# Zero-fill of the layer-0 edge-value buffer on the Pool engine: rows covered and place in the setup order

A Trainium2 kernel in raw Bass, reviewed for correctness before it was run.

## The reference

~~~python
import numpy as np
import jax
import jax.numpy as jnp
def _softmax(x, axis=-1):
    return jax.nn.softmax(x, axis=axis)
def _gelu(x):
    return jax.nn.gelu(x, approximate=True)
def _silu(x):
    return jax.nn.silu(x)
def _sigmoid(x):
    return jax.nn.sigmoid(x)
def _layernorm(x, axis=-1, eps=1e-05):
    m = jnp.mean(x, axis=axis, keepdims=True)
    v = jnp.var(x, axis=axis, keepdims=True)
    return (x - m) / jnp.sqrt(v + eps)
def _scatter_add(tgt, idx, src, axis=0):
    return tgt.at[idx].add(src)
def _segment_sum(src, seg, n):
    return jax.ops.segment_sum(src, seg, n)
kernel_name = 'mk_adaln_d2_jaxref_r8_912b45'
def setup_inputs(seed: int=0):
    np.random.seed(seed)
    _w = jnp.asarray
    def _L0_attn_setup():
        import jax, jax.numpy as jnp
        import numpy as np
        def _rope_tables(T, d):
            half = d // 2
            i = jnp.arange(half, dtype=jnp.float32)
            theta = 10000.0 ** (-2.0 * i / d)
            m = jnp.arange(T, dtype=jnp.float32)[:, None]
            ang = m * theta[None, :]
            return (jnp.cos(ang), jnp.sin(ang))
        def _rotate(v, cos, sin):
            B, T, d = v.shape
            half = d // 2
            v2 = v.reshape(B, T, half, 2)
            even, odd = (v2[..., 0], v2[..., 1])
            c = cos[None, :, :]
            s = sin[None, :, :]
            new_even = even * c - odd * s
            new_odd = even * s + odd * c
            return jnp.stack([new_even, new_odd], axis=-1).reshape(B, T, d)
        key = jax.random.key(seed)
        k1, k2, k3, k4 = jax.random.split(key, 4)
        B, T, d = (4, 256, 128)
        x = jax.random.normal(k1, (B, T, d), dtype=jnp.float32)
        scale = 0.02
        Wq = jax.random.normal(k2, (d, d), dtype=jnp.float32) * scale
        Wk = jax.random.normal(k3, (d, d), dtype=jnp.float32) * scale
        Wv = jax.random.normal(k4, (d, d), dtype=jnp.float32) * scale
        return {'x': x, 'Wq': Wq, 'Wk': Wk, 'Wv': Wv}
    _L0_attn_in = _L0_attn_setup()
    def _L0_ffn_setup():
        import jax, jax.numpy as jnp
        import numpy as np
        BLOCK = 16
        _GRID = jnp.array([0.0, 0.5, 1.0, 1.5, 2.0, 3.0, 4.0, 6.0], dtype=jnp.float32)
        _MID = jnp.array([0.25, 0.75, 1.25, 1.75, 2.5, 3.5, 5.0], dtype=jnp.float32)
        def fp4_quant_dequant(x):
            shape = x.shape
            xb = x.reshape(shape[:-1] + (shape[-1] // BLOCK, BLOCK))
            scale = jnp.max(jnp.abs(xb), axis=-1, keepdims=True) / 6.0
            scale = jnp.maximum(scale, jnp.float32(1e-12))
            xn = xb / scale
            idx = jnp.searchsorted(_MID, jnp.abs(xn))
            q = _GRID[idx] * jnp.sign(xn) * scale
            return q.reshape(shape)
        def fp4_linear(x, w):
            xq = fp4_quant_dequant(x)
            wq = fp4_quant_dequant(w)
            return jnp.einsum('bsk,nk->bsn', xq, wq)
        key = jax.random.key(seed)
        k1, k2, k3, k4 = jax.random.split(key, 4)
        H, I = (128, 352)
        x = jax.random.normal(k1, (4, 512, H), dtype=jnp.float32)
        w_gate = jax.random.normal(k2, (I, H), dtype=jnp.float32) * 0.02
        w_up = jax.random.normal(k3, (I, H), dtype=jnp.float32) * 0.02
        w_down = jax.random.normal(k4, (H, I), dtype=jnp.float32) * 0.02
        return {'x': x, 'w_gate': w_gate, 'w_up': w_up, 'w_down': w_down}
    _L0_ffn_in = _L0_ffn_setup()
    _L0_c = _w((lambda *s: np.random.randn(*s).astype(np.float32) * 0.05)(2, 128))
    _L0_wmod = _w((lambda *s: np.random.randn(*s).astype(np.float32) * 0.05)(128, 6 * 128) * 128 ** (-0.5))
    def _L1_attn_setup():
        import jax, jax.numpy as jnp
        import numpy as np
        D_MODEL = 128
        SCALE = float(np.sqrt(D_MODEL))
        key = jax.random.key(seed)
        k1, k2, k3 = jax.random.split(key, 3)
        input_data = jax.random.normal(k1, (4, 256, D_MODEL), dtype=jnp.float32)
        qk = jax.random.normal(k2, (D_MODEL, D_MODEL), dtype=jnp.float32) / SCALE
        ov = jax.random.normal(k3, (D_MODEL, D_MODEL), dtype=jnp.float32) / SCALE
        return {'input_data': input_data, 'qk': qk, 'ov': ov}
    _L1_attn_in = _L1_attn_setup()
    def _L1_ffn_setup():
        import jax, jax.numpy as jnp
        import numpy as np
        H = 128
        I = 64
        E = 8
        K = 2
        SI = I * 2
        B, S = (2, 128)
        def _mlp(x, gw, uw, dw):
            return jax.nn.silu(x @ gw.T) * (x @ uw.T) @ dw.T
        key = jax.random.key(seed)
        ks = jax.random.split(key, 9)
        s = 0.02
        return {'x': jax.random.normal(ks[0], (B, S, H), jnp.float32), 'gate_w': jax.random.normal(ks[1], (E, H), jnp.float32) * s, 'lb_bias': jnp.zeros((E,), jnp.float32), 'expert_gate_w': jax.random.normal(ks[2], (E, I, H), jnp.float32) * s, 'expert_up_w': jax.random.normal(ks[3], (E, I, H), jnp.float32) * s, 'expert_down_w': jax.random.normal(ks[4], (E, H, I), jnp.float32) * s, 'shared_gate_w': jax.random.normal(ks[5], (SI, H), jnp.float32) * s, 'shared_up_w': jax.random.normal(ks[6], (SI, H), jnp.float32) * s, 'shared_down_w': jax.random.normal(ks[7], (H, SI), jnp.float32) * s}
    _L1_ffn_in = _L1_ffn_setup()
    _L1_c = _w((lambda *s: np.random.randn(*s).astype(np.float32) * 0.05)(2, 128))
    _L1_wmod = _w((lambda *s: np.random.randn(*s).astype(np.float32) * 0.05)(128, 6 * 128) * 128 ** (-0.5))
    _d = {'L0_attn_x': _L0_attn_in['x'], 'L0_attn_Wq': _L0_attn_in['Wq'], 'L0_attn_Wk': _L0_attn_in['Wk'], 'L0_attn_Wv': _L0_attn_in['Wv'], 'L0_ffn_w_gate': _L0_ffn_in['w_gate'], 'L0_ffn_w_up': _L0_ffn_in['w_up'], 'L0_ffn_w_down': _L0_ffn_in['w_down'], 'L0_c': _L0_c, 'L0_wmod': _L0_wmod, 'L1_attn_qk': _L1_attn_in['qk'], 'L1_attn_ov': _L1_attn_in['ov'], 'L1_ffn_gate_w': _L1_ffn_in['gate_w'], 'L1_ffn_lb_bias': _L1_ffn_in['lb_bias'], 'L1_ffn_expert_gate_w': _L1_ffn_in['expert_gate_w'], 'L1_ffn_expert_up_w': _L1_ffn_in['expert_up_w'], 'L1_ffn_expert_down_w': _L1_ffn_in['expert_down_w'], 'L1_ffn_shared_gate_w': _L1_ffn_in['shared_gate_w'], 'L1_ffn_shared_up_w': _L1_ffn_in['shared_up_w'], 'L1_ffn_shared_down_w': _L1_ffn_in['shared_down_w'], 'L1_c': _L1_c, 'L1_wmod': _L1_wmod}
    _x0 = _d['L0_attn_x']
    _d['L0_attn_x'] = jax.random.normal(jax.random.fold_in(jax.random.key(seed), 1), (2, 2048, 128), dtype=_x0.dtype)
    del _x0
    return _d
def reference(L0_attn_x, L0_attn_Wq, L0_attn_Wk, L0_attn_Wv, L0_ffn_w_gate, L0_ffn_w_up, L0_ffn_w_down, L0_c, L0_wmod, L1_attn_qk, L1_attn_ov, L1_ffn_gate_w, L1_ffn_lb_bias, L1_ffn_expert_gate_w, L1_ffn_expert_up_w, L1_ffn_expert_down_w, L1_ffn_shared_gate_w, L1_ffn_shared_up_w, L1_ffn_shared_down_w, L1_c, L1_wmod):
    def _L0_attn_ref(x, Wq, Wk, Wv):
        import jax, jax.numpy as jnp
        import numpy as np
        def _rope_tables(T, d):
            half = d // 2
            i = jnp.arange(half, dtype=jnp.float32)
            theta = 10000.0 ** (-2.0 * i / d)
            m = jnp.arange(T, dtype=jnp.float32)[:, None]
            ang = m * theta[None, :]
            return (jnp.cos(ang), jnp.sin(ang))
        def _rotate(v, cos, sin):
            B, T, d = v.shape
            half = d // 2
            v2 = v.reshape(B, T, half, 2)
            even, odd = (v2[..., 0], v2[..., 1])
            c = cos[None, :, :]
            s = sin[None, :, :]
            new_even = even * c - odd * s
            new_odd = even * s + odd * c
            return jnp.stack([new_even, new_odd], axis=-1).reshape(B, T, d)
        B, T, d = x.shape
        cos, sin = _rope_tables(T, d)
        Q = jnp.einsum('btd,ed->bte', x, Wq)
        K = jnp.einsum('btd,ed->bte', x, Wk)
        V = jnp.einsum('btd,ed->bte', x, Wv)
        Qr = _rotate(Q, cos, sin)
        Kr = _rotate(K, cos, sin)
        scores = jnp.einsum('bqd,bkd->bqk', Qr, Kr) / jnp.sqrt(jnp.float32(d))
        mask = jnp.tril(jnp.ones((T, T), dtype=bool), k=1)
        scores = jnp.where(mask[None, :, :], scores, -jnp.inf)
        attn = jax.nn.softmax(scores, axis=-1)
        out = jnp.einsum('bqk,bkd->bqd', attn, V)
        return out
    def _L0_ffn_ref(x, w_gate, w_up, w_down):
        import jax, jax.numpy as jnp
        import numpy as np
        BLOCK = 16
        _GRID = jnp.array([0.0, 0.5, 1.0, 1.5, 2.0, 3.0, 4.0, 6.0], dtype=jnp.float32)
        _MID = jnp.array([0.25, 0.75, 1.25, 1.75, 2.5, 3.5, 5.0], dtype=jnp.float32)
        def fp4_quant_dequant(x):
            shape = x.shape
            xb = x.reshape(shape[:-1] + (shape[-1] // BLOCK, BLOCK))
            scale = jnp.max(jnp.abs(xb), axis=-1, keepdims=True) / 6.0
            scale = jnp.maximum(scale, jnp.float32(1e-12))
            xn = xb / scale
            idx = jnp.searchsorted(_MID, jnp.abs(xn))
            q = _GRID[idx] * jnp.sign(xn) * scale
            return q.reshape(shape)
        def fp4_linear(x, w):
            xq = fp4_quant_dequant(x)
            wq = fp4_quant_dequant(w)
            return jnp.einsum('bsk,nk->bsn', xq, wq)
        gate = fp4_linear(x, w_gate)
        y = fp4_linear(x, w_up)
        h = jax.nn.silu(gate) * y
        return fp4_linear(h, w_down)
    def _L1_attn_ref(input_data, qk, ov):
        import jax, jax.numpy as jnp
        import numpy as np
        D_MODEL = 128
        SCALE = float(np.sqrt(D_MODEL))
        S = input_data.shape[1]
        scores = jnp.einsum('bsd,de,bte->bst', input_data, qk, input_data) / SCALE
        causal = jnp.tril(jnp.ones((S, S), dtype=bool))
        scores = jnp.where(causal, scores, -jnp.inf)
        attn = jax.nn.softmax(scores, axis=-1)
        return jnp.einsum('bst,btd,de->bse', attn, input_data, ov)
    def _L1_ffn_ref(x, gate_w, lb_bias, expert_gate_w, expert_up_w, expert_down_w, shared_gate_w, shared_up_w, shared_down_w):
        import jax, jax.numpy as jnp
        import numpy as np
        H = 128
        I = 64
        E = 8
        K = 2
        SI = I * 2
        B, S = (2, 128)
        def _mlp(x, gw, uw, dw):
            return jax.nn.silu(x @ gw.T) * (x @ uw.T) @ dw.T
        b, s, h = x.shape
        xf = x.reshape(-1, h)
        logits = xf @ gate_w.T + lb_bias
        scores = jax.nn.sigmoid(logits.astype(jnp.float32))
        topw, topi = jax.lax.top_k(scores, K)
        topw = (topw / (topw.sum(-1, keepdims=True) + 1e-08)).astype(x.dtype)
        out = jnp.zeros_like(xf)
        for e in range(E):
            m = topi == e
            sel = m.any(axis=-1)
            cnt = m.sum()
            wmean = (topw * m).sum() / jnp.maximum(cnt, 1).astype(topw.dtype)
            y = _mlp(xf, expert_gate_w[e], expert_up_w[e], expert_down_w[e])
            out = out + jnp.where(sel[:, None], y * wmean, jnp.zeros((), x.dtype))
        out = out.reshape(b, s, h)
        out = out + _mlp(x, shared_gate_w, shared_up_w, shared_down_w)
        return out
    x = L0_attn_x
    mod = (_silu(L0_c) @ L0_wmod).reshape(L0_c.shape[0], 6, 1, -1)
    sa, ca, ga, sb, cb, gb = (mod[:, 0], mod[:, 1], mod[:, 2], mod[:, 3], mod[:, 4], mod[:, 5])
    ga = (2 * (ga >= 0) - 1) * jnp.maximum(jnp.abs(ga), 0.25)
    gb = (2 * (gb >= 0) - 1) * jnp.maximum(jnp.abs(gb), 0.25)
    h = _layernorm(x, axis=-1) * (1 + ca) + sa
    x = x + ga * _L0_attn_ref(h, L0_attn_Wq, L0_attn_Wk, L0_attn_Wv)
    h = _layernorm(x, axis=-1) * (1 + cb) + sb
    x = x + gb * _L0_ffn_ref(h, L0_ffn_w_gate, L0_ffn_w_up, L0_ffn_w_down)
    mod = (_silu(L1_c) @ L1_wmod).reshape(L1_c.shape[0], 6, 1, -1)
    sa, ca, ga, sb, cb, gb = (mod[:, 0], mod[:, 1], mod[:, 2], mod[:, 3], mod[:, 4], mod[:, 5])
    ga = (2 * (ga >= 0) - 1) * jnp.maximum(jnp.abs(ga), 0.25)
    gb = (2 * (gb >= 0) - 1) * jnp.maximum(jnp.abs(gb), 0.25)
    h = _layernorm(x, axis=-1) * (1 + ca) + sa
    x = x + ga * _L1_attn_ref(h, L1_attn_qk, L1_attn_ov)
    h = _layernorm(x, axis=-1) * (1 + cb) + sb
    x = x + gb * _L1_ffn_ref(h, L1_ffn_gate_w, L1_ffn_lb_bias, L1_ffn_expert_gate_w, L1_ffn_expert_up_w, L1_ffn_expert_down_w, L1_ffn_shared_gate_w, L1_ffn_shared_up_w, L1_ffn_shared_down_w)
    return x
_drawn_inputs = setup_inputs
def setup_inputs(seed=0):
    import zlib
    import numpy as np
    out = dict(_drawn_inputs(seed))
    spreads = {'L1_ffn_lb_bias': (0.0, 0.8)}
    factors = {'L0_attn_Wq': 8.0,
     'L0_attn_Wk': 8.0,
     'L0_attn_Wv': 8.0,
     'L0_ffn_w_gate': 8.0,
     'L0_ffn_w_up': 8.0,
     'L0_ffn_w_down': 8.0,
     'L0_c': 8.0,
     'L0_wmod': 8.0,
     'L1_ffn_gate_w': 8.0,
     'L1_ffn_expert_gate_w': 8.0,
     'L1_ffn_expert_up_w': 8.0,
     'L1_ffn_expert_down_w': 8.0,
     'L1_ffn_shared_gate_w': 8.0,
     'L1_ffn_shared_up_w': 8.0,
     'L1_ffn_shared_down_w': 8.0}
    for name, (base, spread) in spreads.items():
        noise = np.random.default_rng([zlib.crc32(name.encode()), seed]).standard_normal(out[name].shape)
        drawn = base * np.exp(spread * noise) if base else spread * noise
        out[name] = jnp.asarray(drawn.astype(out[name].dtype))
    for name, factor in factors.items():
        out[name] = (out[name] * factor).astype(out[name].dtype)
    return out
~~~

## The kernel before

This version failed with a data race:

~~~text
RaceCondition: Serialization hazard (Pool instruction with Q7 core 6 writing SBUF partitions 96-111 then Pool instruction with Q7 core 0 writing SBUF partitions 96-111): the earlier instruction is Pool instruction #11 and engine Pool is only synchronized with Pool instructions through #7 when the current instruction issues; two Q7 cores both reading, or both writing, the same 16 SBUF partitions at the same time can corrupt data and hang the Pool engine (seen on trn2 hardware). Make the Pool engine wait for the earlier instruction's completion before it issues the current one.
Earlier instruction:
I-121 :  PL Memset out=[dt.float32@ones_set:[[128, 128], [1, 128]]] mode=Const constant=1065353216  update:S[zeroed]++1
Current instruction:
I-122 :  PL Memset out=[dt.float32@moe_raw_set+184320:[[1920, 32], [1, 1032]]] mode=Const constant=0  update:S[edge_zeroed]++1
~~~

Parts that the change does not touch are left out, as marked.

~~~python
from contextlib import ExitStack
import concourse.bass as bass
import numpy as np
from concourse import mybir
P = 128
BATCH, SEQ, D = 2, 2048, 128
TILES = SEQ // P
GROUP = 4
GROUPS = TILES // GROUP
BANK = 512
INNER = 352
BLOCK = 16
EXPERTS, EI, SI = 8, 64, 128
PAIRS = EXPERTS // 2
UNITS = PAIRS + 1
K_TILES = -(-INNER // P)
K_SIZE = [min(P, INNER - k * P) for k in range(K_TILES)]
LN_EPS = 1e-5
BIG = 1e30
ROUND = 1.5 * 2.0 ** 22
TIES_DOWN = 1.0 - 2.0 ** -22
EXPONENT = 0x7F800000
ODD = V_W = P + 1
ALU = mybir.AluOpType
ACT = mybir.ActivationFunctionType
AX = mybir.AxisListType
# ... lines 27 to 34 left out
EDGE_FROM = 9
# ... lines 36 to 49 left out
SCORES_BEFORE, SCORES = before(lambda l, i: len(score_chunks(l, i)))
TURNS_BEFORE, TURNS = before(lambda l, i: len(turn_chunks(l, i)))
SLOTS = 2 * TILES
FFN_LAG, DOWN_LAG = 6, 8
WAITS_AT_HEAD = {FFN_LAG: 11, TILES + 1: 8, TILES + 5: 10}
# ... lines 55 to 67 left out
NEXT_SLOT = SLOTS - GROUP
# ... lines 69 to 86 left out
TURN_AT = {key: n + 1 for n, key in enumerate([(b, *key) for b in range(BATCH) for key in turn_order(b)])}
ALL_TURNS = len(TURN_AT)
XN_ORDER = []
# ... lines 90 to 93 left out
XN_AT = {key: n for n, key in enumerate(XN_ORDER)}
Q_READY = 3 * GROUPS
ROPE_SUMS = 2 * (GROUPS - 1)
NORM_GROUPS = (2 * GROUPS, 2 * GROUPS, GROUPS)
parts_before, MAX_PARTS = before(lambda l, i: len(score_chunks(l, i)) if len(score_chunks(l, i)) > 1 else 0)
def build(nc, x, cos, sin, wq, wk, wv, w_gate, w_up, w_down, c0, wmod0, qk, ov, gate_w, lb_bias,
          e_gate, e_up, e_down, s_gate, s_up, s_down, c1, wmod1, out):
    ctx = ExitStack()
    with ctx:
        def sb(name, shape, dt=F32):
            return ctx.enter_context(nc.sbuf_tensor(name, shape, dt))
        def sem(name):
            return ctx.enter_context(nc.semaphore(name))
# ... lines 107 to 109 left out
        RAW = ["c", "wq", "wk", "wv", "gate_w"]
        raw = sb("raw", [P, len(RAW), P])
        RAW_AT = {name: n for n, name in enumerate(RAW)}
        moe_raw = sb("moe_raw", [P, 3 * UNITS, P])
        EDGE_TILE = EDGE_FROM // GROUP * GROUP
        EDGE = slice(P - 32, P)
        v_edge = moe_raw[:].rearrange("p n d -> p (n d)")[:, 0:(TILES - EDGE_TILE) * V_W].rearrange(
            "p (t n) -> p t n", n=V_W)
        wv_s = sb("wv_s", [P, BATCH, P])
# ... lines 119 to 133 left out
        COLUMNS = ((0, 0), (0, 1), (1, 0), (1, 1), (1, 3), (1, 4), (1, 5), (0, 2), (0, 5))
# ... lines 135 to 169 left out
        up_t, low_t = hT[:, 2 * BANK:3 * BANK], hT[:, 3 * BANK:4 * BANK]
        row_max = sb("row_max", [P, 2, GROUP])
        neg_max = sb("neg_max", [P, 2])
        rsum = sb("rsum", [P, 2])
        xq = sb("xq", [P, GROUP * P])
        qa = sb("qa", [P, BANK])
        qp = sb("qp", [P, BANK])
        ha = sb("ha", [P, INNER])
        hp = sb("hp", [P, INNER])
        qs = sb("qs", [P, 3, BANK // BLOCK])
        xqT = sb("xqT", [P, GROUP * P])
        hT_group = sb("hT_group", [P, GROUP * P])
        silu_g = sb("silu_g", [P, 2, INNER])
        hq = sb("hq", [P, 2, INNER])
        hqT = sb("hqT", [P, K_TILES * P])
        qh = sb("qh", [P, 3, INNER // BLOCK])
        logits_sb = sb("logits_sb", [P, BATCH * TILES, EXPERTS])
        ALL = BATCH * TILES
        rt = [hT[:, n * ALL * EXPERTS:(n + 1) * ALL * EXPERTS].rearrange("p (t e) -> p t e", e=EXPERTS)
              for n in range(6)]
        rc = sb("rc", [P, 8, ALL])
        unsel = xn[:].rearrange("p g n -> p (g n)").bitcast(BF16).rearrange("p (t n) -> p t n", n=P)
        unselT = v_sb[:].rearrange("p t n -> p (t n)")[:, 0:SEQ].bitcast(BF16)
        totals = sb("totals", [P, 2 * EXPERTS])
        mean_w = sb("mean_w", [P, 4, EXPERTS])
        mean_c = sb("mean_c", [P, PAIRS])
        MOE_DEPTH = 4
        moe_s, moe_y = (probs[:, 0, n * 2 * BANK:(n + 1) * 2 * BANK].rearrange("p (k n) -> p k n", n=BANK)
                        for n in range(2))
        moe_h = probs[:, 1, :].rearrange("p (k n) -> p k n", n=BANK)
        moe_h_parts = [t[:].rearrange("p (k n) -> p k n", n=BANK) for t in k_parts]
        moe_in = q_parts[0][:].rearrange("p (k part n) -> p k part n", part=2, n=BANK)
        moe_w = [t[:, 0:3 * UNITS * P] for t in h_parts]
        DOWN_AT = 2 * UNITS * P
        ps = ctx.enter_context(nc.psum_tensor("ps", [P, 8 * BANK], F32))
        def bank(n, a=0, b=BANK, rows=P):
            return ps[0:rows, n * BANK + a:n * BANK + b]
        TURN, OUT_AT, GATE, UP = 4, 5, 6, 7
        DOWN = slice(2 * P, 3 * P)
        SUMS = bank(7, 3 * P, 3 * P + 2 * EXPERTS)
        x_loaded = sem("x_loaded")
        c_loaded = sem("c_loaded")
        attn_w_loaded = sem("attn_w_loaded")
        layer1_w_loaded = sem("layer1_w_loaded")
        rope_loaded = sem("rope_loaded")
        x_first_loaded = sem("x_first_loaded")
        rope_first_loaded = sem("rope_first_loaded")
        fp4_w_loaded = sem("fp4_w_loaded")
        edge_zeroed = sem("edge_zeroed")
        v_edge_loaded = sem("v_edge_loaded")
        moe_w_loaded = sem("moe_w_loaded")
        out_stored = sem("out_stored")
        consts = sem("consts")
        zeroed = sem("zeroed")
        setup_act = sem("setup_act")
        setup_dve = sem("setup_dve")
        fp4_scaled = sem("fp4_scaled")
        fp4_rounded = sem("fp4_rounded")
        fp4_gated = sem("fp4_gated")
        setup_pe = sem("setup_pe")
        dve_step = sem("dve_step")
        xn_ready = sem("xn_ready")
        xn0_ready = sem("xn0_ready")
        proj_ready = sem("proj_ready")
        v_proj_ready = sem("v_proj_ready")
        roped = sem("roped")
        q_ready = sem("q_ready")
        q_high = sem("q_high")
        keys_ready = sem("keys_ready")
        rope_summed = sem("rope_summed")
        rope_high = sem("rope_high")
        v_ready = sem("v_ready")
        scores_ready = sem("scores_ready")
        max_part = sem("max_part")
        max_ready = sem("max_ready")
        exp_done = sem("exp_done")
        turned = sem("turned")
        copied = sem("copied")
        tanh_ready = sem("tanh_ready")
        var_ready = [sem(f"var_ready_{k}") for k in ("inner", "first")]
        rstd_ready = [sem(f"rstd_ready_{k}") for k in ("inner", "first")]
        shift_ready = sem("shift_ready")
        xn1_ready = sem("xn1_ready")
        h_step = sem("h_step")
        xq_grid = sem("xq_grid")
        xq_step = sem("xq_step")
        hq_step = sem("hq_step")
        pv_done = sem("pv_done")
        x_attn = sem("x_attn")
        xq_ready = sem("xq_ready")
        gu_ready = sem("gu_ready")
        gu_used = sem("gu_used")
        hq_grid = sem("hq_grid")
        hq_ready = sem("hq_ready")
        down_ready = sem("down_ready")
        x_ffn = sem("x_ffn")
        logits_ready = sem("logits_ready")
        logits_sum = sem("logits_sum")
        sigm_ready = sem("sigm_ready")
        unsel_ready = sem("unsel_ready")
        unsel_turned = sem("unsel_turned")
        unselT_ready = sem("unselT_ready")
        unsel_zeroed = sem("unsel_zeroed")
        moe_w_turned = sem("moe_w_turned")
        moe_w_ready = sem("moe_w_ready")
        sums_ready = sem("sums_ready")
        mean_ready = sem("mean_ready")
        totals_ready = sem("totals_ready")
        gb_ready = sem("gb_ready")
        moe_gu_ready = sem("moe_gu_ready")
        moe_silu = sem("moe_silu")
        moe_h_ready = sem("moe_h_ready")
        moe_product = sem("moe_product")
        moe_h_high = sem("moe_h_high")
        moe_in_high = sem("moe_in_high")
        moe_in_ready = sem("moe_in_ready")
        moe_down = sem("moe_down")
        moe_y_ready = sem("moe_y_ready")
        moe_turned = sem("moe_turned")
        out_ready = sem("out_ready")
        x_view = x.rearrange("b (t p) d -> p b t d", p=P)
        out_view = out.rearrange("b (t p) d -> p (b t) d", p=P)
        fp4_at = {"g": 0, "u": K_TILES * P, "d": 2 * K_TILES * P}
        def fp4_rows(name):
            return [fp4_q[0:rows, fp4_at[name] + k * P:fp4_at[name] + (k + 1) * P] for k, rows in enumerate(K_SIZE)]
        blocks = lambda t: t.rearrange("p (k e) -> p k e", e=BLOCK)
        fp4_wide = lambda k: fp4_s[:, k, :].unsqueeze(2).to_broadcast([P, FP4_BLOCKS, BLOCK])
        SETUP_T = [[raw[:, RAW_AT["wq"], :], raw[:, RAW_AT["wk"], :], raw[0:EXPERTS, RAW_AT["gate_w"], :]],
                   [wv_s[:, b, :] for b in range(BATCH)],
                   fp4_rows("g"), fp4_rows("u")] + \
            [[fp4_d[:, b, k * P:k * P + rows] for k, rows in enumerate(K_SIZE)] for b in range(BATCH)]
        block = ctx.enter_context(nc.Block())
        @block.sync
        def _(sp):
            for l, c in enumerate((c0, c1)):
                sp.dma_start(raw[2 * l:2 * l + 2, RAW_AT["c"], :], c).then_inc(c_loaded, 16)
            for l, w in enumerate((wmod0, wmod1)):
                sp.dma_start(wmod_sb[:, l, :], w).then_inc(c_loaded, 16)
            for name, w in (("wq", wq), ("wk", wk), ("wv", wv)):
                sp.dma_start(raw[:, RAW_AT[name], :], w).then_inc(attn_w_loaded, 16)
            sp.dma_start(raw[0:EXPERTS, RAW_AT["gate_w"], :], gate_w).then_inc(attn_w_loaded, 16)
            def load_x(b, t, n, loaded):
                sp.dma_start(x_sb[:, b * TILES + t:b * TILES + t + n, :], x_view[:, b, t:t + n]).then_inc(loaded, 16)
            def load_rope(a, z, loaded):
                sp.dma_start(rope_cos[:, a:z], cos[:, a:z]).then_inc(loaded, 16)
                sp.dma_start(rope_sin[:, a:z], sin[:, a:z]).then_inc(loaded, 16)
            load_x(0, 0, TILES // 2, x_first_loaded)
            whole = INNER // P
            for name, w in (("g", w_gate), ("u", w_up)):
                at = fp4_at[name]
                sp.dma_start(fp4_raw[:, at:at + whole * P].rearrange("p (k h) -> p k h", h=P),
                             w[0:whole * P, :].rearrange("(k p) h -> p k h", p=P)).then_inc(fp4_w_loaded, 16)
                sp.dma_start(fp4_raw[0:INNER - whole * P, at + whole * P:at + (whole + 1) * P],
                             w[whole * P:, :]).then_inc(fp4_w_loaded, 16)
            sp.dma_start(fp4_raw[:, fp4_at["d"]:], w_down).then_inc(fp4_w_loaded, 16)
            load_rope(0, BANK, rope_first_loaded)
            load_x(0, TILES // 2, TILES // 2, x_loaded)
            sp.dma_start(qk_sb[:], qk).then_inc(layer1_w_loaded, 16)
            sp.dma_start(ov_raw[:], ov).then_inc(layer1_w_loaded, 16)
            sp.dma_start(lb_row[:], lb_bias.partition_broadcast(P)).then_inc(layer1_w_loaded, 16)
            load_rope(BANK, SEQ, rope_loaded)
            load_x(1, 0, TILES, x_loaded)
            sp.wait_ge(edge_zeroed, 1)
            for b in range(BATCH):
                for g in range(EDGE_TILE // GROUP, GROUPS):
                    sp.wait_ge(v_ready, b * 2 * GROUPS + g + 1)
                    if b and g == EDGE_TILE // GROUP:
                        sp.wait_ge(x_attn, (b - 1) * SLOTS + TILES)
                    tiles = slice(g * GROUP - EDGE_TILE, (g + 1) * GROUP - EDGE_TILE)
                    sp.dma_start(v_edge[P - 1:P, tiles, :], v_sb[0:1, g * GROUP:(g + 1) * GROUP, :]).then_inc(v_edge_loaded, 16)
            EDGES = BATCH * (GROUPS - EDGE_TILE // GROUP)
            sp.wait_ge(v_edge_loaded, 16 * EDGES)
            sp.wait_ge(x_attn, (BATCH - 1) * SLOTS + TILES)
            for n, (shared, pairs) in enumerate(((s_gate, e_gate), (s_up, e_up), (s_down, e_down))):
                at = n * UNITS
                sp.dma_start(moe_raw[:, at, :], shared).then_inc(moe_w_loaded, 16)
                if n < 2:
                    sp.dma_start(moe_raw[:, at + 1:at + UNITS, :],
                                 pairs.rearrange("(q a) i h -> (a i) q h", a=2)).then_inc(moe_w_loaded, 16)
                else:
                    sp.dma_start(moe_raw[:, at + 1:at + UNITS, :].rearrange("h q (a i) -> h (q a) i", a=2),
                                 pairs.rearrange("e h i -> h e i")).then_inc(moe_w_loaded, 16)
            for b in range(BATCH):
                for g in range(GROUPS):
                    sp.wait_ge(out_ready, b * GROUPS + g + 1)
                    sp.dma_start(out_view[:, bass.ds(b * TILES + g * GROUP, GROUP), :],
                                 x_sb[:, bass.ds(b * TILES + g * GROUP, GROUP), :]).then_inc(out_stored, 16)
            sp.wait_ge(out_stored, 16 * BATCH * GROUPS)
        @block.gpsimd
        def _(pool):
            pool.memset(ident[:], 0.0).then_inc(zeroed, 1)
            for name in ("g", "u"):
                at = fp4_at[name] + (K_TILES - 1) * P
                pool.wait_ge(zeroed, 1 + (name == "u"))
                pool.memset(fp4_raw[K_SIZE[-1]:P, at:at + P], 0.0).then_inc(zeroed, 1)
            pool.wait_ge(zeroed, 3)
            pool.memset(mask0[:], 0.0).then_inc(zeroed, 1)
            pool.memset(mask1[:], 0.0).then_inc(zeroed, 1)
            pool.memset(half[:], -0.5).then_inc(zeroed, 1)
            pool.memset(ones[:], 1.0).then_inc(zeroed, 1)
            pool.memset(v_edge[EDGE, :, :], 0.0).then_inc(edge_zeroed, 1)
            pool.memset(v_sb[:, :, P:V_W], 1.0).then_inc(zeroed, 1)
            pool.memset(unpick[:], 0.0).then_inc(zeroed, 1)
            pool.iota(priority[:], pattern=[[-1, EXPERTS]], base=EXPERTS, channel_multiplier=0,
                      allow_small_or_imprecise_dtypes=True).then_inc(zeroed, 1)
            pool.wait_ge(zeroed, 10)
            pool.affine_select(out=ident[:], in_=ident[:], compare_op=ALU.not_equal, fill=1.0, base=0,
                               pattern=[[-1, P]], channel_multiplier=1).then_inc(consts, 1)
            pool.affine_select(out=mask0[:], in_=mask0[:], compare_op=ALU.is_ge, fill=-BIG, base=1,
                               pattern=[[-1, P + 2]], channel_multiplier=1).then_inc(consts, 1)
            pool.affine_select(out=mask1[:], in_=mask1[:], compare_op=ALU.is_ge, fill=-BIG, base=0,
                               pattern=[[-1, P]], channel_multiplier=1).then_inc(consts, 1)
            uv = unpick[:].rearrange("p q (a i) -> p q a i", a=2)
            pool.affine_select(out=uv, in_=uv, compare_op=ALU.not_equal, fill=-BIG, base=0,
                               pattern=[[-2, PAIRS], [-1, 2], [0, EI]], channel_multiplier=1).then_inc(consts, 1)
            pool.wait_ge(consts, 4)
            pool.tensor_copy(ident_b[:], ident[:]).then_inc(consts, 1)
            def first_rsqrt(n):
                pool.wait_ge(var_ready[1], n)
                pool.tensor_tensor(rstd[:, 2, :], veps[:, 2, :], half[:, 0, :], ALU.pow).then_inc(rstd_ready[1], 1)
            def scale_and_shift(kinds, n):
                rows = slice(0, kinds)
                pool.wait_ge(var_ready[0], n)
                if n > 1:
                    pool.wait_ge(shift_ready, n - 1)
                pool.tensor_scalar(minus_mean[:, rows, :], mv[:, rows, :, 0], -1.0, None, ALU.mult)
                pool.tensor_tensor(rstd[:, rows, :], veps[:, rows, :], half[:, rows, :], ALU.pow).then_inc(rstd_ready[0], 1)
                pool.wait_ge(rstd_ready[0], n)
                pool.tensor_tensor(shift[:, rows, :], minus_mean[:, rows, :], rstd[:, rows, :],
                                   ALU.mult).then_inc(shift_ready, 1)
            first_rsqrt(1)
            first_rsqrt(2)
            pool.wait_ge(fp4_scaled, 1)
            pool.tensor_tensor(fp4_q, fp4_q, fp4_abs, ALU.add).then_inc(fp4_rounded, 1)
            pool.wait_ge(fp4_rounded, 1)
            pool.tensor_tensor(fp4_q, fp4_q, fp4_abs, ALU.subtract).then_inc(fp4_rounded, 1)
            pool.wait_ge(fp4_rounded, 2)
            pool.tensor_tensor(blocks(fp4_q), blocks(fp4_q), fp4_wide(1), ALU.mult).then_inc(fp4_rounded, 1)
            for b in range(BATCH):
                def modulate_1(g):
                    h = xn[:, g, :].rearrange("p (t d) -> p t d", d=P)
                    row = lambda k: mod_row_now[:, k, :].unsqueeze(1).to_broadcast([P, GROUP, P])
                    pool.wait_ge(xn1_ready, b * GROUPS + g + 1)
                    pool.tensor_tensor(h, h, row(1), ALU.mult).then_inc(h_step, 1)
                    pool.wait_ge(h_step, b * 2 * GROUPS + 2 * g + 1)
                    pool.tensor_tensor(h, h, row(0), ALU.add).then_inc(h_step, 1)
                def hq_scaled(n):
                    pool.wait_ge(hq_grid, b * TILES + n + 1)
                    if n >= 2:
                        pool.wait_ge(turned, TURN_AT[b, "hq", n - 2] + 1)
                    pool.tensor_tensor(hq[:, n % 2, :], ha[:], hp[:], ALU.add).then_inc(hq_step, 1)
                    pool.wait_ge(hq_step, b * 2 * TILES + 2 * n + 1)
                    pool.tensor_tensor(hq[:, n % 2, :], hq[:, n % 2, :], hp[:], ALU.subtract).then_inc(hq_step, 1)
                    pool.wait_ge(hq_step, b * 2 * TILES + 2 * n + 2)
                    blocks = hq[:, n % 2, :].rearrange("p (k e) -> p k e", e=BLOCK)
                    pool.tensor_tensor(blocks, blocks, qh[:, 2, :].unsqueeze(2).to_broadcast(
                        [P, INNER // BLOCK, BLOCK]), ALU.mult).then_inc(hq_ready, 1)
                def xq_scaled(g):
                    pool.wait_ge(xq_grid, b * GROUPS + g + 1)
                    if g >= 1:
                        pool.wait_ge(turned, TURN_AT[b, "fp4_in", g - 1] + 1)
                    pool.tensor_tensor(xq[:], qa[:], qp[:], ALU.add).then_inc(xq_step, 1)
                    pool.wait_ge(xq_step, b * 2 * GROUPS + 2 * g + 1)
                    pool.tensor_tensor(xq[:], xq[:], qp[:], ALU.subtract).then_inc(xq_step, 1)
                    pool.wait_ge(xq_step, b * 2 * GROUPS + 2 * g + 2)
                    blocks = xq[:].rearrange("p (k e) -> p k e", e=BLOCK)
                    pool.tensor_tensor(blocks, blocks, qs[:, 2, :].unsqueeze(2).to_broadcast(
                        [P, GROUP * P // BLOCK, BLOCK]), ALU.mult).then_inc(xq_ready, 1)
                def rope_sum(g, which):
                    total = rope_t[:, 2 * which, :]
                    pool.wait_ge(roped, b * 4 * GROUPS + 4 * g + 2 * which + 2)
                    pool.tensor_tensor(total, total, rope_t[:, 2 * which + 1, :], ALU.add).then_inc(rope_summed, 1)
                def rope_low(g, which):
                    high, low = (t[:, g * BANK:(g + 1) * BANK] for t in (k_parts, q_parts)[which])
                    pool.wait_ge(rope_high, b * ROPE_SUMS + 2 * (g - 1) + which + 1)
                    pool.tensor_tensor(low, rope_t[:, 2 * which, :], high.bitcast(F32), ALU.subtract).then_inc(q_ready, 1)
                def keys_low(g):
                    cols = slice(g * BANK, (g + 1) * BANK)
                    pool.wait_ge(copied, TURN_AT[b, "norm2", g] + 1)
                    pool.tensor_tensor(h_parts[1][:, cols], hT[:, cols], h_parts[0][:, cols].bitcast(F32),
                                       ALU.subtract).then_inc(keys_ready, 1)
                for s in range(SLOTS):
                    at = lambda first: group_at(s, first)
                    if early_group(s, K0_SLOT + 1) is not None:
                        rope_low(early_group(s, K0_SLOT + 1), 0)
                    if early_group(s, Q0_SLOT + 1) is not None:
                        rope_low(early_group(s, Q0_SLOT + 1), 1)
                    if early_group(s, K0_SLOT) is not None:
                        rope_sum(early_group(s, K0_SLOT), 0)
                    if early_group(s, Q0_SLOT) is not None:
                        rope_sum(early_group(s, Q0_SLOT), 1)
                    if at(NORM1_SLOT + 1) is not None:
                        modulate_1(at(NORM1_SLOT + 1))
                    if ffn_tile(s, FFN_LAG) is not None:
                        hq_scaled(s - FFN_LAG)
                    if early_group(s, NORM0_SLOT) is not None:
                        first_rsqrt(b * GROUPS + early_group(s, NORM0_SLOT) + 1)
                    if b + 1 < BATCH and s in (NEXT_SLOT - 2, NEXT_SLOT):
                        first_rsqrt((b + 1) * GROUPS + (s == NEXT_SLOT) + 1)
                    if s % GROUP == GROUP - 1:
                        scale_and_shift(1 + (at(NORM2_SLOT) is not None), b * 2 * GROUPS + s // GROUP + 1)
                    if at(NORM2_SLOT + 2) is not None:
                        keys_low(at(NORM2_SLOT + 2))
                    if at(FP4_SLOT) is not None:
                        xq_scaled(at(FP4_SLOT))
            pool.wait_ge(logits_ready, BATCH * GROUPS)
            pool.memset(unsel, 0.0).then_inc(unsel_zeroed, 1)
        @block.tensor
        def _(pe):
            pe.wait_ge(consts, 5)
            pe.wait_ge(c_loaded, 64)
            pe.transpose(bank(TURN, 0, 2 * BATCH), raw[0:2 * BATCH, RAW_AT["c"], :],
                         ident[0:2 * BATCH, 0:2 * BATCH]).then_inc(setup_pe, 1)
            pe.wait_ge(setup_act, 1)
            for n, (l, chunk) in enumerate(COLUMNS):
                mm = pe.matmul(bank(3, 2 * n, 2 * n + 2), wmod_sb[:, l, chunk * P:(chunk + 1) * P],
                               silu_c[:, 2 * l:2 * l + 2], start=True, stop=True)
            mm.then_inc(setup_pe, 1)
            pe.wait_ge(setup_dve, 1)
            for b in range(BATCH):
                pe.matmul(bank(b, 0, 2 * P), silu_cb[:, b, :], wmod_sb[:, 0, 3 * P:5 * P], start=True, stop=True)
            for b in range(BATCH):
                mm = pe.matmul(bank(2, b * P, (b + 1) * P), silu_cb[:, 2 + b, :], wmod_sb[:, 1, 2 * P:3 * P],
                               start=True, stop=True)
            mm.then_inc(setup_pe, 1)
            def turn_normed(g):
                for t in range(GROUP):
                    mm = pe.transpose(bank(TURN, t * P, (t + 1) * P), xn[:, g, t * P:(t + 1) * P], ident[:])
                mm.then_inc(turned, 1)
            def keep_clock(free_bank, times):
                for _ in range(times):
                    pe.matmul(bank(free_bank), ident_b[:], unpick[:].rearrange("p q n -> p (q n)"), start=True, stop=True)
            def project_0(g, which):
                for dst, w in zip((GATE, UP), ((wkT, wkrT), (wqT, wqrT))[which]):
                    pe.matmul(bank(dst), w[:], hT[:, g * BANK:(g + 1) * BANK], start=True, stop=True).then_inc(proj_ready, 1)
            pe.wait_ge(attn_w_loaded, 16 * 4)
            for n, group in enumerate(SETUP_T):
                if n == 2:
                    pe.wait_ge(xn0_ready, 1)
                    pe.wait_ge(setup_act, 2)
                    turn_normed(0)
                    pe.wait_ge(copied, 1)
                    project_0(0, 0)
                    keep_clock(3, 46)
                    pe.wait_ge(roped, 2)
                    project_0(0, 1)
                    pe.wait_ge(roped, 4)
                if n == 1:
                    pe.wait_ge(setup_dve, 2)
                if n == 2:
                    pe.wait_ge(fp4_rounded, 3)
                if n == 4:
                    pe.wait_ge(fp4_gated, BATCH)
                if n >= GROUP:
                    pe.wait_ge(setup_act, n - GROUP + 2)
                for k, src in enumerate(group):
                    mm = pe.transpose(bank(TURN + n % GROUP, k * P, k * P + src.shape[0], src.shape[1]), src,
                                      ident[0:src.shape[0], 0:src.shape[0]])
                mm.then_inc(setup_pe, 1)
            pe.wait_ge(setup_act, 1 + len(SETUP_T))
            def score_products(s, c):
                layer, i = divmod(s, TILES)
                keys = (k_parts, h_parts)[layer]
                start, width = score_chunks(layer, i)[c]
                last = c == len(score_chunks(layer, i)) - 1
                full = width // P * P
                tile = slice(i * P, (i + 1) * P)
                def products(cols, stop):
                    passes = ((0, 0), (0, 1), (1, 0))
                    for n, (q, k) in enumerate(passes):
                        mm = pe.matmul(ps[:, cols], q_parts[q][:, tile], keys[k][:, cols],
                                       start=(n == 0), stop=(stop and n == len(passes) - 1))
                    return mm
                beyond = 2 if width > full else 0
                within = beyond if full < BANK and edge_by_vector(layer, i) else 0
                mm = products(slice(start, start + full + within), not last)
                if last:
                    mm = pe.matmul(ps[:, start + full - P:start + full + within], ident_b[:],
                                   (mask0, mask1)[layer][:, 0:P + within], start=False, stop=True)
                    if beyond > within:
                        alone = slice(start + full, start + full + 2)
                        products(alone, False)
                        mm = pe.matmul(ps[:, alone], ident_b[:], mask0[:, P:P + 2], start=False, stop=True)
                mm.then_inc(scores_ready, 1)
            def project_v_of(batch, g, weights):
                for t in range(GROUP):
                    mm = pe.matmul(bank(UP, t * P, (t + 1) * P), hT[:, (g * GROUP + t) * P:(g * GROUP + t + 1) * P],
                                   weights[:, bass.ds(batch, 1), :].rearrange("p a n -> p (a n)"),
                                   start=True, stop=True)
                mm.then_inc(v_proj_ready, 1)
            def first_values_and_scores(b, batch):
                pe.wait_ge(roped, (b + 1) * 4 * GROUPS + 4)
                project_v_of(batch, 0, wv_g)
                pe.wait_ge(q_ready, (b + 1) * Q_READY + 2)
                score_products(0, 0)
            pe.wait_ge(setup_dve, 3)
            first_values_and_scores(-1, 0)
            for b in range(BATCH):
                def bank_free(key):
                    pe.wait_ge(copied, TURN_AT[b, *key])
                def out_of_bank(key):
                    pe.wait_ge(copied, TURN_AT[b, *key] + 1)
                def turn_group(key):
                    kind, g = key
                    if kind == "fp4_in":
                        pe.wait_ge(xq_ready, b * GROUPS + g + 1)
                        bank_free(key)
                        for t in range(GROUP):
                            mm = pe.transpose(bank(TURN, t * P, (t + 1) * P), xq[:, t * P:(t + 1) * P], ident[:])
                        mm.then_inc(turned, 1)
                        return
                    if kind in ("norm0", "next"):
                        pe.wait_ge(xn0_ready, b * GROUPS + g + 1 + (GROUPS if kind == "next" else 0))
                    else:
                        pe.wait_ge(xn_ready, b * len(XN_AT) + XN_AT[key] + 1)
                    bank_free(key)
                    turn_normed(g)
                def project_v(g, weights):
                    project_v_of(b, g, weights)
                def project_0_in(s):
                    k, q, v = (early_group(s, first) for first in (K0_SLOT, Q0_SLOT, V0_SLOT))
                    if s > FFN_LAG and (k, q, v) != (None, None, None):
                        pe.wait_ge(gu_used, b * TILES + s - FFN_LAG)
                    if v is not None:
                        pe.wait_ge(roped, b * 4 * GROUPS + 4 * v + 4)
                        project_v(v, wv_g)
                    if k is not None:
                        out_of_bank(("norm0", k))
                        pe.wait_ge(v_ready, b * 2 * GROUPS + k)
                        if s == 0:
                            pe.wait_ge(logits_sum, b * GROUPS)
                        project_0(k, 0)
                    if q is not None:
# ... lines 603 to 763 left out
            for b in range(BATCH):
# ... lines 765 to 799 left out
                N = UNITS * GROUPS
                LEAD = MOE_DEPTH - 1
# ... lines 802 to 812 left out
        def _(act):
# ... lines 814 to 986 left out
            for b in range(BATCH):
                N = UNITS * GROUPS
# ... lines 989 to 1014 left out
        def _(dve):
# ... lines 1016 to 1109 left out
            for b in range(BATCH):
# ... lines 1111 to 1157 left out
                def finish(s):
# ... lines 1159 to 1161 left out
                    if edge_by_vector(layer, i):
                        per_batch = GROUPS - EDGE_TILE // GROUP
                        dve.wait_ge(v_edge_loaded, 16 * (b * per_batch + (i + 1) // GROUP - EDGE_TILE // GROUP + 1))
                        edge = acc[EDGE, :]
                        link(dve.scalar_tensor_tensor(out=edge, in0=v_edge[EDGE, i + 1 - EDGE_TILE, :],
                                                      scalar=probs[EDGE, s % 2, (i + 1) * P:(i + 1) * P + 1],
                                                      in1=edge, op0=ALU.mult, op1=ALU.add))
                    link(dve.reciprocal(rsum[:, s % 2:s % 2 + 1], acc[:, P:V_W]))
# ... lines 1170 to 1327 left out
            for b in range(BATCH):
                N = UNITS * GROUPS
# ... lines 1330 to 1354 left out
_INS = ["L0_attn_x", "L0_attn_Wq", "L0_attn_Wk", "L0_attn_Wv", "L0_ffn_w_gate", "L0_ffn_w_up", "L0_ffn_w_down",
# ... lines 1356 to 1364 left out
def kernel(**inputs):
# ... lines 1366 to 1369 left out
    for name in _INS:
        a = np.ascontiguousarray(inputs[name])
        arrays[f"in_{name}"] = a
        args.append(nc.dram_tensor(f"in_{name}", a.shape, mybir.dt.from_np(a.dtype), kind="ExternalInput").ap())
    tables = []
    for name, a in zip(("cos", "sin"), rope_tables()):
        arrays[f"table_{name}"] = a
        tables.append(nc.dram_tensor(f"table_{name}", a.shape, F32, kind="ExternalInput").ap())
    out = nc.dram_tensor("out", (BATCH, SEQ, D), F32, kind="ExternalOutput").ap()
# ... lines 1379 to 1382 left out
~~~

## The change

Late layer-0 query tiles add the one key just past their diagonal block on the Vector engine, from `v_edge`, a view of `moe_raw` in which only partition 127 is loaded and the other rows of the last quadrant must be zero. The zero-fill now covers all 128 partitions, so each Q7 core writes the partitions it writes in the neighbouring full-height Pool instructions. It also moves from the constant memsets to just after the first two `first_rsqrt` calls, keeping the longer fill out of the earliest setup. `edge_zeroed` still releases the edge DMAs on the sync queue.

~~~diff
--- before.py
+++ after.py
@@ -366,9 +366,8 @@
             pool.memset(mask0[:], 0.0).then_inc(zeroed, 1)
             pool.memset(mask1[:], 0.0).then_inc(zeroed, 1)
             pool.memset(half[:], -0.5).then_inc(zeroed, 1)
             pool.memset(ones[:], 1.0).then_inc(zeroed, 1)
-            pool.memset(v_edge[EDGE, :, :], 0.0).then_inc(edge_zeroed, 1)
             pool.memset(v_sb[:, :, P:V_W], 1.0).then_inc(zeroed, 1)
             pool.memset(unpick[:], 0.0).then_inc(zeroed, 1)
             pool.iota(priority[:], pattern=[[-1, EXPERTS]], base=EXPERTS, channel_multiplier=0,
                       allow_small_or_imprecise_dtypes=True).then_inc(zeroed, 1)
@@ -398,8 +397,9 @@
                 pool.tensor_tensor(shift[:, rows, :], minus_mean[:, rows, :], rstd[:, rows, :],
                                    ALU.mult).then_inc(shift_ready, 1)
             first_rsqrt(1)
             first_rsqrt(2)
+            pool.memset(v_edge[:], 0.0).then_inc(edge_zeroed, 1)
             pool.wait_ge(fp4_scaled, 1)
             pool.tensor_tensor(fp4_q, fp4_q, fp4_abs, ALU.add).then_inc(fp4_rounded, 1)
             pool.wait_ge(fp4_rounded, 1)
             pool.tensor_tensor(fp4_q, fp4_q, fp4_abs, ALU.subtract).then_inc(fp4_rounded, 1)
~~~

## The check

The check is the build for the chip, then a run in the instruction-level simulator with its race detector on. The run must end, and the outputs must be finite and agree with the reference within bounds. The ways it can end:

A. it passes
B. a data race: two accesses to the same memory (SBUF, PSUM or DRAM) that nothing orders, a PSUM bank conflict among them
C. a semaphore race: a wait that different increments can meet, or an increment or clear that is not ordered with a wait and can change what the wait sees
D. deadlock or hang: instructions wait on each other for ever, whether the build finds the cycle, the simulator stops, or the run times out
E. NaN or inf turns up in an output or on the way
F. wrong values: finite, but they differ from the reference by more than the check allows
G. a read of memory that was never written or still holds another tile's data, or an access out of bounds
H. the build refuses the kernel: no space, an operand or instruction that the hardware rules do not allow, or a check of the builder such as low-precision accumulation
I. the chip stops the program with an error

## The review, before the run

**The reported hazard.** The old memset started at partition 96, so core 0 wrote partitions 96-111 while core 6 could still be writing them for `ones`. `pool.memset(v_edge[:], 0.0)` starts at partition 0 and covers 128 rows, so core k stays on 16k..16k+15. The only other visible offset Pool writes are `fp4_raw[K_SIZE[-1]:P, ...]`, which start at 96. They are fenced by `wait_ge(zeroed, 1)`, `2` and `3`. Closed.

**`zeroed` count.** ident 1, two fp4 pads 3, mask0, mask1, half and ones 7, v_sb 8, unpick 9, iota 10. `pool.wait_ge(zeroed, 10)` still matches, because the moved memset counts on `edge_zeroed`.

**Deadlock.** The memset now sits behind `first_rsqrt(2)`, which needs `var_ready[1] >= 2`. The sync queue issues every x, weight and rope load except the MoE weights before `sp.wait_ge(edge_zeroed, 1)`, so nothing the norm needs is behind that wait. Pool already waited there before `fp4_scaled`.

**Extent.** `EDGE_TILE` = 8, so `v_edge` is 8 x 129 = 1032 of the 1920 words in a `moe_raw` row. Rows 0-95 are now written too. The later `moe_raw` loads follow `edge_zeroed`, `v_edge_loaded >= 64` and `x_attn >= 48` on the same queue. A setup scratch aliasing `moe_raw` in the omitted lines would already have clashed on rows 96-127.

**Memset to Vector read.** Pool, `edge_zeroed`, sync, edge DMA, `v_edge_loaded`, Vector is a complete chain. Rows 96-126 hold zero and row 127 holds data. The ones column of `v_sb` precedes `edge_zeroed`, since Pool passed `zeroed >= 10` first.

**Reuse across batches.** The batch-1 DMA waits for `x_attn >= 16`, that is, all batch-0 layer-0 tiles finished. Layer 1 overwrites `v_sb` groups 2 and 3 only after norms that depend on tiles 9-15, whose `finish` follows the edge wait.

**`v_edge_loaded`.** This place deserves the least trust. Four DMAs add 16 each, and Vector waits for 16, 32, 48 and 64. The 32 and 64 waits cover all DMAs that can have been issued by then, because batch 1 is gated by `x_attn`. The 16 and 48 waits are different: group 3's DMA waits only for `v_ready`, not for group 2's completion. The Trainium skill's DMA page says that two DMAs in flight on one semaphore can fill each other's count. The other DMA waits in view ask for totals, and `x_first_loaded` is kept apart from `x_loaded`.

What may save it is a pipeline dependency. Group 3's V projection comes before group 3's DMA. If PE must first reuse the output bank that an earlier edge `finish` released, that `finish` already waited for 16. Whether this holds depends on the omitted slot constants and on `edge_by_vector`. In simulated time group 2's DMA is issued about four slots earlier, if the omitted slot constants place one V projection every four slots.

**`probs` reuse.** The edge step reads `probs[EDGE, s % 2, ...]` on Vector. The exponent of slot s+2 must come later, through Vector's own order of `finish(s)` before the maximum for s+2. With four score banks and a two-deep buffer this order is natural, but the lines are not shown.

**Operands.** `v_edge[EDGE]`, the `probs` scalar and `acc[EDGE]` all start at partition 96, so there is no mixed-quadrant input. These instructions are unchanged and passed the build before.

**Numerics.** `mask0` keeps j <= p+1, so column 128 survives only for p = 127. The other rows compute 0 x 0. The copied ones column also updates the softmax denominator.

The named hazard is closed. The remaining doubt is in the edge path, which the previous run stopped too early to reach.

A 0.47, B 0.14, C 0.26, D 0.03, E 0.01, F 0.04, G 0.02, H 0.02, I 0.01

Forecast: A

## The result

The version failed with a semaphore race.

~~~text
SemaphoreRace: DVE (I-6777) waits for semaphore $109 v_edge_loaded >= 16, which can be met by SP (I-77) (incremented it to 16) and also by SP (I-79) (incremented it to 32): on hardware the wait may pass after either.
~~~

## The repair

A later version passed the same check. Against the failing version:

~~~diff
--- before.py
+++ after.py
@@ -329,18 +329,21 @@
             sp.dma_start(lb_row[:], lb_bias.partition_broadcast(P)).then_inc(layer1_w_loaded, 16)
             load_rope(BANK, SEQ, rope_loaded)
             load_x(1, 0, TILES, x_loaded)
             sp.wait_ge(edge_zeroed, 1)
             for b in range(BATCH):
                 for g in range(EDGE_TILE // GROUP, GROUPS):
                     sp.wait_ge(v_ready, b * 2 * GROUPS + g + 1)
                     if b and g == EDGE_TILE // GROUP:
                         sp.wait_ge(x_attn, (b - 1) * SLOTS + TILES)
+                    done = b * (GROUPS - EDGE_TILE // GROUP) + g - EDGE_TILE // GROUP
+                    if done:
+                        sp.wait_ge(v_edge_loaded, 16 * done)
                     tiles = slice(g * GROUP - EDGE_TILE, (g + 1) * GROUP - EDGE_TILE)
                     sp.dma_start(v_edge[P - 1:P, tiles, :], v_sb[0:1, g * GROUP:(g + 1) * GROUP, :]).then_inc(v_edge_loaded, 16)
             EDGES = BATCH * (GROUPS - EDGE_TILE // GROUP)
             sp.wait_ge(v_edge_loaded, 16 * EDGES)
             sp.wait_ge(x_attn, (BATCH - 1) * SLOTS + TILES)
             for n, (shared, pairs) in enumerate(((s_gate, e_gate), (s_up, e_up), (s_down, e_down))):
                 at = n * UNITS
                 sp.dma_start(moe_raw[:, at, :], shared).then_inc(moe_w_loaded, 16)
                 if n < 2:
~~~

## Why

The fault is in the sync queue's edge loop, which the change did not touch. `EDGE_TILE` is 8, so `for g in range(EDGE_TILE // GROUP, GROUPS)` runs g = 2 and g = 3 for each of two batches. That makes four DMAs, all with `.then_inc(v_edge_loaded, 16)`. In code order they carry the semaphore to 16, 32, 48 and 64.

The Vector engine waits for `16 * (b * per_batch + (i + 1) // GROUP - EDGE_TILE // GROUP + 1)`, where `per_batch` is 2. In batch 0 that is 16 for value tiles of group 2 and 32 for value tiles of group 3. A wait for 16 is meant to say that the first DMA, the one for group 2, has landed.

Before the group-3 DMA the loop has only `sp.wait_ge(v_ready, b * 2 * GROUPS + g + 1)`. That waits for the values of group 3. It says nothing of the group-2 DMA's completion or of the Vector engine having passed its wait for 16. The condition `if b and g == EDGE_TILE // GROUP` is false in batch 0, so no other gate applies.

Both DMAs can therefore be in flight while the Vector engine waits for 16. The tool names this pair: the wait "can be met by SP (I-77) (incremented it to 16) and also by SP (I-79) (incremented it to 32)". In the printed code only these four DMAs raise `v_edge_loaded`, so the increments to 16 and 32 are those for g = 2 and g = 3 of batch 0. The report also means that the checker found no chain through PE and Vector that holds the second DMA back until the wait has passed.

The repair computes `done`, the number of edge DMAs already issued, as 0, 1, 2 and 3 over the four trips. From the second trip on it adds `sp.wait_ge(v_edge_loaded, 16 * done)` before the DMA. At most one edge DMA is then in flight, and the count passes 16·n only after the first n DMAs are complete. A wait for 16 that passes late, at 32, still implies that group 2 has landed. This cures the order and does not merely silence the check; the later version passed.

By the code, the waits at `done` = 1 and 3 do the work, inside each batch. The one at `done` = 2 stands beside `sp.wait_ge(x_attn, (b - 1) * SLOTS + TILES)`, which already holds batch 1 until 16 tiles are counted. It is probably redundant, but a repair without it was not run.

The wider `pool.memset(v_edge[:], 0.0)` and its new place have nothing to do with this message. The wider memset removed the Pool hazard that stopped the earlier run: this run got past it, and the repaired version keeps both. The total `sp.wait_ge(v_edge_loaded, 16 * EDGES)` is for all 64 and was sound throughout.

The evidence does not settle which tile's wait is I-6777, nor whether the wait for 48 would have been reported next, though it has the same shape. No run shows wrong data from the early pass.

## On a chip

Yes, it could do harm: the Trainium skill's "DMA: Bandwidth & Descriptors" says that a DMA's 16 arrives as separate increments, and that two DMAs in flight on one semaphore can fill each other's count, with stale reads seen on trn2. It also says that an HWDGE DMA on k engines gets 16 − k at once; if these one-partition DMAs used k = 4 (not shown), two of them issued while neither had landed would give 24, and the wait for 16 would pass with partition 127 still zero from the fill; in batch 1 the wait for 48 could likewise pass on batch 0's values. That rests on the page and the code; no chip run is shown.

## The review in hindsight

The review found the place and the mechanism. It called `v_edge_loaded` the least trusted, named the waits for 16 and 48, and wrote that "group 3's DMA waits only for `v_ready`, not for group 2's completion". It gave C only 0.26 and forecast A.

The wrong step was "What may save it is a pipeline dependency." It gave weight to a possible chain from a `finish` that had waited for 16, through a PE bank, to group 3's V projection, without a line that closed it. The omitted slot constants may have made that hard to check, but an order that cannot be quoted should have counted as missing.

The next support, "In simulated time group 2's DMA is issued about four slots earlier", is about likely timing. The message says only that either increment can meet the wait, so a gap in time was no defence.

The sync loop itself showed the gap: between two DMAs on `v_edge_loaded` it had no wait on that semaphore. The review had also noted that the other visible DMA waits ask for totals, which marked this one as the exception.

Its closing of the Pool hazard held, and its remark that the earlier run stopped too early to reach the edge path was right.

## What to carry to other kernels

When several DMAs raise one semaphore and a reader waits for a partial count, look for a line that holds the next DMA until the earlier count is complete, or until the reader has passed. A wait on the next DMA's source data, or a gap of several pipeline slots, is not by itself that line. Here the repair was to wait in the issuing queue, before each further DMA, for the full count of all the DMAs issued so far. After a fix to a fault that stopped a run early, check the code beyond that point as if it had never run.
